# A change to a kernel

A Trainium2 kernel in Tile. Each change is traced through the code before it is run; then its result is given, and at the end why.

## The inputs

From the reference program:

~~~python
kernel_name = 'mk_prb_d1_jaxref_r8_d2275f'
_drawn_inputs = setup_inputs
def setup_inputs(seed: int=0):
    np.random.seed(seed)
    _w = jnp.asarray
    def _L0_attn_setup():
        import jax, jax.numpy as jnp
        import numpy as np
        B, S, E, H = (2, 256, 128, 8)
        DH = E // H
        F = DH // 2
        key = jax.random.key(seed)
        ks = jax.random.split(key, 7)
        sc = E ** (-0.5)
        return {'x': jax.random.normal(ks[0], (B, S, E), dtype=jnp.float32), 'Wq': jax.random.normal(ks[1], (E, E), dtype=jnp.float32) * sc, 'Wk': jax.random.normal(ks[2], (E, E), dtype=jnp.float32) * sc, 'Wv': jax.random.normal(ks[3], (E, E), dtype=jnp.float32) * sc, 'norm_w': jnp.ones((H, DH), dtype=jnp.float32), 'Wo': jax.random.normal(ks[4], (E, E), dtype=jnp.float32) * sc, 'bo': jnp.zeros((E,), dtype=jnp.float32), 'diff_weight': jnp.float32(0.2)}
    _L0_attn_in = _L0_attn_setup()
    def _L0_ffn_setup():
        import jax, jax.numpy as jnp
        import numpy as np
        D_MODEL, FF_DIM = (128, 256)
        N_SHARED, N_ROUTED, TOP_K = (1, 8, 2)
        BATCH, SEQ = (2, 256)
        key = jax.random.key(seed)
        ks = jax.random.split(key, 8)
        init = lambda k, shape: jax.random.normal(k, shape, jnp.float32) * 0.02
        x = jax.random.normal(ks[0], (BATCH, SEQ, D_MODEL), jnp.float32)
        Wg = init(ks[1], (D_MODEL, N_ROUTED))
        Ws1 = init(ks[2], (D_MODEL, FF_DIM))
        Ws3 = init(ks[3], (D_MODEL, FF_DIM))
        Ws2 = init(ks[4], (FF_DIM, D_MODEL))
        We1 = init(ks[5], (N_ROUTED, D_MODEL, FF_DIM))
        We3 = init(ks[6], (N_ROUTED, D_MODEL, FF_DIM))
        We2 = init(ks[7], (N_ROUTED, FF_DIM, D_MODEL))
        return {'x': x, 'Wg': Wg, 'Ws1': Ws1, 'Ws3': Ws3, 'Ws2': Ws2, 'We1': We1, 'We3': We3, 'We2': We2}
    _L0_ffn_in = _L0_ffn_setup()
    _d = {'L0_attn_x': _L0_attn_in['x'], 'L0_attn_Wq': _L0_attn_in['Wq'], 'L0_attn_Wk': _L0_attn_in['Wk'], 'L0_attn_Wv': _L0_attn_in['Wv'], 'L0_attn_norm_w': _L0_attn_in['norm_w'], 'L0_attn_Wo': _L0_attn_in['Wo'], 'L0_attn_bo': _L0_attn_in['bo'], 'L0_attn_diff_weight': _L0_attn_in['diff_weight'], 'L0_ffn_Wg': _L0_ffn_in['Wg'], 'L0_ffn_Ws1': _L0_ffn_in['Ws1'], 'L0_ffn_Ws3': _L0_ffn_in['Ws3'], 'L0_ffn_Ws2': _L0_ffn_in['Ws2'], 'L0_ffn_We1': _L0_ffn_in['We1'], 'L0_ffn_We3': _L0_ffn_in['We3'], 'L0_ffn_We2': _L0_ffn_in['We2']}
    _x0 = _d['L0_attn_x']
    _d['L0_attn_x'] = jax.random.normal(jax.random.fold_in(jax.random.key(seed), 1), (8, 512, 128), dtype=_x0.dtype)
    del _x0
    return _d
def setup_inputs(seed=0):
    import zlib
    import numpy as np
    out = dict(_drawn_inputs(seed))
    spreads = {'L0_attn_norm_w': (1.0, 0.2), 'L0_attn_bo': (0.0, 0.1)}
    factors = {'L0_ffn_Wg': 8.0,
     'L0_ffn_Ws1': 8.0,
     'L0_ffn_Ws3': 8.0,
     'L0_ffn_Ws2': 8.0,
     'L0_ffn_We1': 8.0,
     'L0_ffn_We3': 8.0,
     'L0_ffn_We2': 8.0}
    for name, (base, spread) in spreads.items():
        noise = np.random.default_rng([zlib.crc32(name.encode()), seed]).standard_normal(out[name].shape)
        drawn = base * np.exp(spread * noise) if base else spread * noise
        out[name] = jnp.asarray(drawn.astype(out[name].dtype))
    for name, factor in factors.items():
        out[name] = (out[name] * factor).astype(out[name].dtype)
    return out
~~~

## The kernel

This version passes the check below. Parts that the changes do not touch are left out, as marked.

~~~python
from contextlib import ExitStack
import concourse.bass as bass
import concourse.tile as tile
from concourse import mybir
from concourse.ap import dram_disjoint_views
from concourse.masks import make_identity, make_upper_triangular
from concourse._compat import with_exitstack
F32 = mybir.dt.float32
F32R = mybir.dt.float32r
I32 = mybir.dt.int32
AF = mybir.ActivationFunctionType
ALU = mybir.AluOpType
AX = mybir.AxisListType
PSUM = bass.MemoryType.PSUM
P = 128
H, DH, F = 8, 16, 8
LN_EPS = 1e-05
RMS_EPS = 1.1920928955078125e-07
TOP_K, N_SHARED = 2, 1
# ... lines 20 to 43 left out
):
    nc = tc.nc
    B, S, E = x.shape
    NT = S // P
    NE, _, FF = We1.shape
    NF = FF // P
    OUT_SCALE = 0.5 / (N_SHARED + TOP_K)
    TILES = B * NT
    BLOCKS = TOP_K * TILES + NE
    QUAD = 4
    QUADS = BLOCKS // QUAD
    assert BLOCKS % QUAD == 0
    const = ctx.enter_context(tc.tile_pool(name="const", bufs=1))
    p1 = ctx.enter_context(tc.tile_pool(name="p1", bufs=1))
    p2 = ctx.enter_context(tc.tile_pool(name="p2", bufs=2))
    p3 = ctx.enter_context(tc.tile_pool(name="p3", bufs=3))
    p4 = ctx.enter_context(tc.tile_pool(name="p4", bufs=4))
    p8 = ctx.enter_context(tc.tile_pool(name="p8", bufs=8))
    p9 = ctx.enter_context(tc.tile_pool(name="p9", bufs=9))
    ps_1 = ctx.enter_context(tc.tile_pool(name="ps_1", bufs=1, space=PSUM))
    ps_3 = ctx.enter_context(tc.tile_pool(name="ps_3", bufs=3, space=PSUM))
    dram = ctx.enter_context(tc.tile_pool(name="dram", bufs=1, space=bass.MemoryType.DRAM))
    def small_psum(name):
        return ps_3.tile([P, S], F32, tag="mm", name=name)
# ... lines 68 to 72 left out
    w_raw = const.tile([P, 4, E], F32, name="w_raw")
# ... lines 74 to 77 left out
    ident = const.tile([P, P], F32, name="ident")
# ... lines 79 to 88 left out
    dw = const.tile([P, 1], F32, name="dw")
    nw = const.tile([P, 1], F32, name="nw")
    bo_b = const.tile([P, E], F32, name="bo_b")
    s1 = const.tile([P, FF], F32, name="s1")
    s3 = const.tile([P, FF], F32, name="s3")
    s2 = const.tile([P, NF, E], F32, name="s2")
    def later_loads():
        nc.sync.dma_start(
            out=noughts.rearrange("a (p e) -> (a p) e", e=2 * LONG // P), in_=zeros[:, : 2 * LONG // P]
        )
        nc.sync.dma_start(out=dw, in_=diff_weight.partition_broadcast(P))
        nc.sync.dma_start(out=nw, in_=norm_w.rearrange("h (e o) -> (h e) o", o=1))
        nc.sync.dma_start(out=bo_b, in_=bo.partition_broadcast(P))
        nc.sync.dma_start(out=s1, in_=Ws1)
        nc.sync.dma_start(out=s3, in_=Ws3)
        nc.sync.dma_start(out=s2, in_=Ws2.rearrange("(c p) d -> p c d", p=P))
        nc.sync.dma_start(out=results[TOP_K * T + BLOCKS * P :, :], in_=zeros[0:1, :])
    WIDE = 2 * FF + NF * E
# ... lines 107 to 112 left out
    qst = []
    kst = []
    for i in range(2):
        vals.append(const.tile([P, NT, H, 32], F32, name=f"vals{i}"))
        qst.append(const.tile([P, H, S], F32R, name=f"qst{i}"))
        kst.append(const.tile([P, H, S], F32R, name=f"kst{i}"))
    nc.vector.memset(kst[0].bitcast(F32), 1.0)
    nc.gpsimd.memset(qst[0].bitcast(F32), 0.0)
    def later_constants():
        nc.gpsimd.memset(ones, 1.0)
        for e in range(NE):
            nc.gpsimd.memset(rev[:, e : e + 1], float(NE - e))
        for v in vals:
            nc.gpsimd.memset(v, 1.0)
    state = {b: {} for b in range(B)}
    gate = const.tile([P, TILES, NE], F32, name="gate")
    def norm(b):
        xt = xn[b]
        stats = p2.tile([P, NT, 6], F32, tag="stats", name=f"stats_{b}")
        both = p2.tile([P, NT, 2], F32, tag="both", name=f"both_{b}")
        for t in range(NT):
            nc.vector.bn_stats(stats[:, t, :], xt[:, t, :])
        for t in range(NT):
            nc.vector.bn_aggr(both[:, t, :], stats[:, t, :])
        rstd = p2.tile([P, NT], F32, tag="rstd", name=f"rstd_{b}")
# ... lines 138 to 146 stand in the diff
    def keep_tokens(b):
        nc.sync.dma_start(
            out=tokens[b * S : (b + 1) * S, :].rearrange("(p t) e -> p t e", t=NT), in_=xn[b]
        )
    def turn(b):
        px = small_psum(f"px_{b}")
# ... lines 153 to 163 stand in the diff
                pg[:, i * NE : (i + 1) * NE], xnT[:, t * P : (t + 1) * P], wg, start=True, stop=True
            )
    share = const.tile([P, TOP_K, TILES], F32, name="share")
    weights_at = const.tile([P, BLOCKS], mybir.dt.uint32, name="weights_at")
    tokens_at = const.tile([P, BLOCKS], mybir.dt.uint32, name="tokens_at")
    results_at = const.tile([P, BLOCKS], mybir.dt.uint32, name="results_at")
    slot_share = const.tile([P, BLOCKS], F32, name="slot_share")
    def route():
        numbers, row, own, spare = (counted[n] for n in ("numbers", "row", "own", "spare"))
        wide = [P, TILES, NE]
# ... lines 174 to 179 stand in the diff
        picked = temp("picked", [P, TOP_K, TILES, NE])
        first = temp("first", [P, TILES])
        left = gate
        for k in range(TOP_K):
            top = share[:, k, :]
            nc.vector.tensor_reduce(top, left, AX.X, ALU.max)
            nc.vector.tensor_tensor(at, left, top.unsqueeze(2).to_broadcast(wide), ALU.is_equal)
            nc.vector.tensor_tensor(at, at, rev.unsqueeze(1).to_broadcast(wide), ALU.mult)
            nc.vector.tensor_reduce(first, at, AX.X, ALU.max)
            nc.vector.tensor_tensor(
                picked[:, k], at, first.unsqueeze(2).to_broadcast(wide), ALU.is_equal
            )
# ... lines 192 to 204 stand in the diff
        for k in range(TOP_K):
# ... lines 206 to 212 stand in the diff
        )
        ends = p2.tile([P, NE, TILES], F32, tag="h", name="ends")
        nc.vector.tensor_tensor_scan(
# ... lines 216 to 219 left out
            ALU.mult,
            ALU.add,
# ... lines 222 to 227 left out
        steps = temp("steps", [P, TILES])
        nc.vector.tensor_scalar(steps, numbers[:, :TILES], float(P), None, ALU.mult)
        full = rest.rearrange("p t e -> p (t e)").rearrange("p (e t) -> p e t", e=NE)
        nc.vector.tensor_tensor(
            full,
            count.unsqueeze(2).to_broadcast([P, NE, TILES]),
            steps.unsqueeze(1).to_broadcast([P, NE, TILES]),
            ALU.is_gt,
        )
        used = temp("used", [P, NE])
# ... lines 238 to 244 stand in the diff
            numbers[:, :BLOCKS].unsqueeze(2).to_broadcast([P, BLOCKS, NE - 1]),
            behind[:, : NE - 1].unsqueeze(1).to_broadcast([P, BLOCKS, NE - 1]),
            ALU.is_ge,
        )
        owner = temp("owner", [P, BLOCKS])
        nc.vector.tensor_reduce(owner, past, AX.X, ALU.add)
        nc.vector.tensor_scalar(owner, owner, float(P), row, ALU.mult, ALU.add)
        nc.vector.tensor_copy(weights_at, owner)
        nc.vector.tensor_tensor(behind, behind, used, ALU.subtract)
        nc.vector.scalar_tensor_tensor(behind, behind, float(P), begin, ALU.mult, ALU.subtract)
        nc.vector.tensor_tensor(
            counts, counts, behind.unsqueeze(2).to_broadcast([P, NE, TILES]), ALU.add
        )
        nc.vector.tensor_tensor(
            at,
            counts.rearrange("p e t -> p t e"),
# ... lines 261 to 266 stand in the diff
            nc.vector.tensor_copy(place[:, k, :], first)
        part = const.tile([P, TOP_K, TILES], I32, name="part")
        nc.vector.tensor_scalar(part, place, 7, None, ALU.logical_shift_right)
        block = temp("block", [P, TOP_K, TILES])
        nc.vector.tensor_copy(block, part)
# ... lines 272 to 278 stand in the diff
        size = [P, GROUP, BLOCKS]
        begun = 0
        def count_in(here, what):
            nonlocal begun
            for t in range(GROUP):
                nc.tensor.matmul(
                    pi[:, : 2 * BLOCKS],
                    here[:, t, :],
                    what[:, t].rearrange("p i j -> p (i j)"),
                    start=(begun == 0),
# ... lines 289 to 296 stand in the diff
                here,
                numbers[:, :P].unsqueeze(1).to_broadcast([P, GROUP, P]),
                inner[:, k, gs].unsqueeze(2).to_broadcast([P, GROUP, P]),
                ALU.is_equal,
            )
            what = p2.tile([P, GROUP, 2, BLOCKS], F32, tag="h", name=f"what_{k}_{g}")
            nc.vector.tensor_tensor(
                what[:, :, 1],
                numbers[:, :BLOCKS].unsqueeze(1).to_broadcast(size),
                block[:, k, gs].unsqueeze(2).to_broadcast(size),
                ALU.is_equal,
            )
            for i, v in enumerate((own, share)):
                nc.vector.tensor_tensor(
                    what[:, :, i],
                    what[:, :, 1],
# ... lines 313 to 341 stand in the diff
        other = temp("other", [P, BLOCKS])
        nc.vector.tensor_scalar(other, mine, float(T), float(-T), ALU.is_gt, ALU.mult)
        nc.vector.scalar_tensor_tensor(other, mine, -1.0, other, ALU.add, ALU.add)
        nc.vector.tensor_scalar(tokens_at, other, 0.0, None, ALU.max)
# ... lines 346 to 354 stand in the diff
        wide = experts.rearrange("(e p) f -> e p f", p=P)
        for c in range(NF):
            nc.gpsimd.dma_start(
                out=wide[:, :, 2 * FF + c * E : 2 * FF + (c + 1) * E],
                in_=We2[:, c * P : (c + 1) * P, :],
            )
    def fetch(q):
        xq = p2.tile([P, QUAD, E], F32, tag="xq", name=f"xq_{q}")
# ... lines 363 to 368 stand in the diff
                out=xq[:, n, :],
                out_offset=None,
                in_=tokens[:, :],
                in_offset=bass.IndirectOffsetOnAxis(ap=tokens_at[:, j : j + 1], axis=0),
            )
            nc.gpsimd.indirect_dma_start(
                out=w,
                out_offset=None,
                in_=experts[:, :],
# ... lines 378 to 415 stand in the diff
            for c in range(NF):
                f = 2 * FF + c * E
# ... lines 418 to 423 stand in the diff
            nc.scalar.activation(
                y[:, n, :],
                py[:, n * P : (n + 1) * P],
                AF.Identity,
# ... lines 428 to 439 stand in the diff
                out_offset=bass.IndirectOffsetOnAxis(ap=results_at[:, j : j + 1], axis=0),
# ... lines 441 to 447 stand in the diff
        if st["sums"] == 2:
            nc.sync.dma_start(out=out[b].rearrange("(p t) e -> p t e", t=NT), in_=st["r"])
            del state[b]
# ... lines 451 to 459 stand in the diff
            y = p2.tile([P, NT, E], F32, tag="xq" if k else "y", name=f"ym_{b}_{k}")
# ... lines 461 to 486 stand in the diff
                nc.sync.dma_start(
                    out=q[64 * half + SHIFT : 64 * half + SHIFT + 2]
                    .bitcast(F32)
                    .rearrange("p u s -> p (u s)"),
                    in_=noughts,
                )
        for part, i in ((0, 0), (0, 1), (1, 0), (1, 1)):
            dst = (q, k)[i]
            for s in range(2):
                row_of = (2 * part + s, part + 2 * s)[i]
                for half in range(2):
# ... lines 498 to 507 stand in the diff
                xnT[:, t * P : (t + 1) * P],
                w_t[:, 0, :],
# ... lines 510 to 520 stand in the diff
        most = p2.tile([P, NT, 2, 2], F32, tag="most", name=f"most_{b}_{w}")
        for u in range(2):
            for t in range(NT):
                free = (b, w) == (0, 0) or (b, w, u) == (0, 1, 0)
                tag = "sc" if free and t % 2 else "mx"
                sc = ps_1.tile([P, 2, S], F32, tag=tag, name=f"mx_{b}_{w}_{u}_{t}")
# ... lines 527 to 534 left out
                nc.vector.tensor_reduce(most[:, t, u, :], sc, AX.X, ALU.max, negate=True)
                yield
        parts = p2.tile([P, 2, 2, 2, NT], F32, tag="parts", name=f"parts_{b}_{w}")
        for i in range(2):
            m = most[:, :, :, i].rearrange("p t u -> p u t")
            nc.vector.tensor_copy(parts[:, i, 0].bitcast(F32R), m)
            nc.vector.tensor_tensor(parts[:, i, 1], m, parts[:, i, 0], ALU.subtract)
        n = 2 * 2 * 2 * NT
# ... lines 543 to 551 stand in the diff
            nc.sync.dma_start(
# ... lines 553 to 559 stand in the diff
            nc.tensor.matmul(
                sc[:, i, :],
                kst[b % 2][ROWS[i], 2 * w + u, c * P : (c + 1) * P],
                qst[b % 2][ROWS[i], 2 * w + u, :],
                start=True,
                stop=True,
            )
        pe = p4.tile([P, 2, S], F32, tag="pe", name=f"pe_{b}_{w}_{c}_{u}")
        nc.scalar.activation(pe, sc, AF.Exp, scale=F**-0.5)
        return pe
    def weigh(b, w, c, pes):
        st = state[b]
        if c == 0:
            st["av"] = ps_1.tile([P, S], F32, tag="av", name=f"av_{b}_{w}")
        for u in range(2):
            for i in range(2):
                g = 2 * u + i
                nc.tensor.matmul(
                    st["av"][32 * g : 32 * g + 32, :],
                    vals[b % 2][:, c, 2 * w + u, :],
                    pes[u][:, i, :],
                    start=(c == 0),
                    stop=(c == NT - 1),
# ... lines 583 to 617 stand in the diff
        )
        half = on.rearrange("p (t u i) e -> p t u i e", u=2, i=2)
# ... lines 620 to 685 stand in the diff
    before = const.tile([P, P], F32, name="before")
    counted = {}
    def count_up():
        make_upper_triangular(nc, before, diag=False)
        for name, shape, pattern, base, step in (
            ("numbers", [P, P], [[1, P]], 0, 0),
            ("row", [P, 1], [[1, 1]], 0, 1),
            ("own", [P, TOP_K, TILES], [[T, TOP_K], [S, B], [1, NT]], 1, NT),
            ("spare", [P, BLOCKS], [[P, BLOCKS]], TOP_K * T + 1, 1),
        ):
            whole = const.tile(shape, I32, name=f"{name}_i")
            nc.gpsimd.iota(whole, pattern, base=base, channel_multiplier=step)
            t = counted[name] = const.tile(shape, F32, name=name)
            nc.gpsimd.tensor_copy(t, whole)
    tiles = iter([(b, w, n) for b in range(B) for w in range(4) for n in range(8)])
    streams = {}
    def next_maxima(n):
        for _ in range(n):
            found = next(tiles, None)
            if found is None:
                return
            b, w, k = found
            if k == 0:
                streams[b, w] = maxima(b, w)
# ... lines 710 to 797 stand in the diff
    "L0_attn_Wk",
    "L0_attn_Wv",
# ... lines 800 to 812 left out
def kernel(**inputs):
# ... lines 814 to 820 left out
    for name in _INS:
        a = _np.ascontiguousarray(inputs[name])
        arrays[f"in_{name}_dram"] = a
        args.append(
            nc.dram_tensor(
# ... lines 826 to 828 left out
    for i, (shape, dtype) in enumerate(_OUTS):
        dt = _mybir.dt.from_np(_np.dtype(dtype))
        args.append(nc.dram_tensor(f"out_{i}_dram", shape, dt, kind="ExternalOutput").ap())
# ... lines 832 to 836 left out
~~~

## The check

Each version is built for the chip and then run in the instruction-level simulator with its race detector on. The run must end, and the outputs must be finite and agree with the reference within bounds. A version can fail by a data race, a semaphore race, a deadlock, NaN or inf, wrong values, a read of memory that it has not written, or a refusal by the build. The simulator fills memory that was never written with NaN and refuses most reads of bytes that still belong to an earlier tile. Tile gives a tile its slot at its first write; tiles of one tag take their slots in the order in which the code first writes them, while other ready work may be reordered; a deadlock over slots is found when the kernel is built. The race detector takes semaphore waits and drains, with what follows from them, as order. Queue order serves between TensorE's matmuls and transposes, except in the row-tile case below; on another engine it does not order a compute instruction's write after an earlier compute instruction's read, whatever the distance. It also counts as data races, when nothing orders them, two engines on one PSUM bank and 32-partition quadrant, reads included; two matmuls from different row tiles of one tiling mode into one bank and quadrant; and two Pool instructions in which different Q7 cores both read or both write the same 16 partitions, the cores being counted from each operand's start partition. A wait on an engine's compute instruction covers its earlier compute instructions. Most reads of SBUF or PSUM bytes last written under another tensor's name are refused, padding included.

## Change 1, to the kernel above

~~~diff
--- before.py
+++ after.py
@@ -138,9 +138,8 @@
         nc.vector.tensor_scalar(rstd, both[:, :, 1], LN_EPS, None, ALU.add)
         nc.gpsimd.tensor_tensor(rstd, rstd, minus_half, ALU.pow)
         yield
-        engine = nc.gpsimd if b in (3, 6) else nc.vector
-        for t in range(NT):
-            engine.tensor_scalar(
+        for t in range(NT):
+            nc.vector.tensor_scalar(
                 xt[:, t, :], xt[:, t, :], both[:, t, 0:1], rstd[:, t : t + 1], ALU.subtract, ALU.mult
             )
         yield
@@ -153,11 +152,9 @@
         for t in range(NT):
             nc.tensor.transpose(px[:, t * P : (t + 1) * P], xn[b][:, t, :], ident)
         xnT = p3.tile([P, S], F32, tag="xnT", name=f"xnT_{b}")
-        nc.scalar.copy(xnT, px)
-        return xnT
+        return xnT, px
     pg = ps_1.tile([P, TILES * NE], F32, tag="av", name="pg")
-    def gates(b):
-        xnT = state[b]["xnT"] if b == 0 else turn(b)
+    def gates(b, xnT):
         for t in range(NT):
             i = b * NT + t
             nc.tensor.matmul(
@@ -174,6 +171,8 @@
         def temp(name, shape=wide):
             return const.tile(shape, F32, name=name)
         place = const.tile([P, TOP_K, TILES], I32, name="place")
+        yield 0, 0
+        yield "late"
         nc.vector.tensor_scalar(gate, gate, 1.0, None, ALU.add)
         nc.vector.reciprocal(gate, gate)
         rest, at = temp("rest"), temp("at")
@@ -192,13 +191,16 @@
             if k == 0:
                 nc.vector.scalar_tensor_tensor(rest, picked[:, 0], -2.0, gate, ALU.mult, ALU.add)
                 left = rest
+                yield 0, 0
+                yield "late"
         nc.vector.tensor_tensor(at, picked[:, 0], picked[:, 1], ALU.add)
-        yield
+        yield 0.9, 1
         flat = at.rearrange("p t e -> p (t e)")
         pc = small_psum("pc")
         n = TILES * NE
         nc.tensor.matmul(pc[:, :n], before, flat, start=True, stop=True)
         nc.tensor.matmul(pc[:, n : 2 * n], ones[:, :P], flat, start=True, stop=True)
+        yield "soon"
         total = temp("total", [P, TILES])
         nc.vector.tensor_tensor(total, share[:, 0, :], share[:, 1, :], ALU.add)
         nc.vector.reciprocal(total, total)
@@ -206,7 +208,7 @@
             nc.vector.scalar_tensor_tensor(
                 share[:, k, :], share[:, k, :], OUT_SCALE, total, ALU.mult, ALU.mult
             )
-        yield
+        yield "late"
         counts = temp("counts", [P, NE, TILES])
         nc.vector.tensor_copy(
             counts, pc[:, n : 2 * n].rearrange("p (t e) -> p e t", e=NE)
@@ -238,7 +240,8 @@
         nc.vector.tensor_reduce(used, full, AX.X, ALU.add)
         behind = temp("behind", [P, NE])
         nc.vector.tensor_tensor_scan(behind, ones[:, :NE], used, 0.0, ALU.mult, ALU.add)
-        yield
+        yield 0, 0
+        yield "late"
         past = p2.tile([P, BLOCKS, NE - 1], F32, tag="th", name="past")
         nc.vector.tensor_tensor(
             past,
@@ -261,6 +264,8 @@
             pc[:, :n].rearrange("p (t e) -> p t e", e=NE),
             ALU.add,
         )
+        yield 0, 0
+        yield "late"
         for k in range(TOP_K):
             nc.vector.tensor_tensor(picked[:, k], picked[:, k], at, ALU.mult)
             nc.vector.tensor_reduce(first, picked[:, k], AX.X, ALU.add)
@@ -272,7 +277,6 @@
         nc.vector.tensor_scalar(part, place, P - 1, None, ALU.bitwise_and)
         inner = temp("inner", [P, TOP_K, TILES])
         nc.vector.tensor_copy(inner, part)
-        yield
         pi = small_psum("pi")
         GROUP = 4
         groups = [(k, g) for k in range(TOP_K) for g in range(0, TILES, GROUP)]
@@ -289,8 +293,7 @@
                     stop=(begun == TOP_K * TILES - 1),
                 )
                 begun += 1
-        aside = []
-        for n, (k, g) in enumerate(groups[:-3]):
+        def ones_of(k, g):
             gs = slice(g, g + GROUP)
             here = p2.tile([P, GROUP, P], F32, tag="th", name=f"here_{k}_{g}")
             nc.vector.tensor_tensor(
@@ -313,29 +316,38 @@
                     v[:, k, gs].unsqueeze(2).to_broadcast(size),
                     ALU.mult,
                 )
-            count_in(here, what)
-            if n % 4 == 3 and aside:
-                count_in(*aside.pop())
-            if n % 4 == 0 and n // 4 < 3:
-                k, g = groups[-1 - n // 4]
-                here = p1.tile([P, GROUP, P], F32, tag="oT", name=f"here_{k}_{g}")
-                what = p1.tile([P, GROUP, 2, BLOCKS], F32, tag="sq", name=f"what_{k}_{g}")
-                for t in range(GROUP):
-                    at_t = slice(g + t, g + t + 1)
+            return here, what
+        def ones_aside(k, g):
+            here = p1.tile([P, GROUP, P], F32, tag="oT", name=f"here_{k}_{g}")
+            what = p1.tile([P, GROUP, 2, BLOCKS], F32, tag="sq", name=f"what_{k}_{g}")
+            for t in range(GROUP):
+                at_t = slice(g + t, g + t + 1)
+                nc.gpsimd.tensor_scalar(
+                    here[:, t, :], numbers, inner[:, k, at_t], None, ALU.is_equal
+                )
+                for i, v in enumerate((own, share)):
                     nc.gpsimd.tensor_scalar(
-                        here[:, t, :], numbers, inner[:, k, at_t], None, ALU.is_equal
+                        what[:, t, i],
+                        numbers[:, :BLOCKS],
+                        block[:, k, at_t],
+                        v[:, k, at_t],
+                        ALU.is_equal,
+                        ALU.mult,
                     )
-                    for i, v in enumerate((own, share)):
-                        nc.gpsimd.tensor_scalar(
-                            what[:, t, i],
-                            numbers[:, :BLOCKS],
-                            block[:, k, at_t],
-                            v[:, k, at_t],
-                            ALU.is_equal,
-                            ALU.mult,
-                        )
-                aside.append((here, what))
-            yield
+            return here, what
+        ready = []
+        aside = []
+        pairs = [groups[i : i + 5] for i in range(0, len(groups), 5)]
+        for some in pairs:
+            aside.append(ones_aside(*some[0]))
+            for group in some[1:]:
+                ready.append(ones_of(*group))
+                yield 0.5, 0
+                count_in(*ready.pop(0))
+                yield "late"
+            yield 0.5, 0
+            count_in(*aside.pop(0))
+            yield "late"
         nc.vector.tensor_copy(slot_share, pi[:, BLOCKS : 2 * BLOCKS])
         mine = temp("mine", [P, BLOCKS])
         nc.vector.tensor_copy(mine, pi[:, :BLOCKS])
@@ -346,9 +358,9 @@
         nc.vector.tensor_scalar(other, mine, 0.5, None, ALU.is_lt)
         nc.vector.tensor_tensor(other, other, spare, ALU.mult)
         nc.vector.scalar_tensor_tensor(results_at, mine, -1.0, other, ALU.add, ALU.add)
-        yield
     blocks, done = {}, {}
     results_of = []
+    stored = set()
     def prepare_dram():
         nc.gpsimd.dma_start(out=experts[:, 0:FF], in_=We1.rearrange("e p f -> (e p) f"))
         nc.gpsimd.dma_start(out=experts[:, FF : 2 * FF], in_=We3.rearrange("e p f -> (e p) f"))
@@ -363,6 +375,8 @@
         ws = []
         blocks[q] = xq, ws
         for n in range(QUAD):
+            yield 0, 0
+            yield "late"
             w = p8.tile([P, WIDE], F32, tag="w", name=f"w_{q}_{n}")
             j = q * QUAD + n
             nc.gpsimd.indirect_dma_start(
@@ -378,38 +392,42 @@
                 in_offset=bass.IndirectOffsetOnAxis(ap=weights_at[:, j : j + 1], axis=0),
             )
             ws.append(w)
-            yield
-    def swiglu(ph, pl, tag, name):
+    def swiglu(products, tag, name):
+        yield 1.75, 2
+        ph, pl = products()
+        yield "soon"
         th = p2.tile([P, S], F32, tag="th", name=f"th_{name}")
         nc.scalar.activation(th, ph, AF.Tanh, scale=0.5)
+        nc.vector.scalar_tensor_tensor(th, th, 1.0, ph, ALU.add, ALU.mult)
+        yield "late"
         h = p2.tile([P, S], F32, tag=tag, name=f"h_{name}")
-        nc.vector.scalar_tensor_tensor(th, th, 1.0, ph, ALU.add, ALU.mult)
         nc.vector.tensor_tensor(h, th, pl, ALU.mult)
         return h
     def expert(q):
+        yield 0.45, 1
         xq, ws = blocks.pop(q)
         px = small_psum(f"pxq_{q}")
         for n in range(QUAD):
             nc.tensor.transpose(px[:, n * P : (n + 1) * P], xq[:, n, :], ident)
+        yield "late"
         xT = p2.tile([P, S], F32, tag="xT", name=f"xT_{q}")
         nc.scalar.copy(xT, px)
-        yield
         hs = []
         for c in range(NF):
-            pair = []
-            for i in range(2):
-                ph = small_psum(f"ph_{q}_{c}_{i}")
-                for n in range(QUAD):
-                    ns = slice(n * P, (n + 1) * P)
-                    f = i * FF + c * P
-                    nc.tensor.matmul(
-                        ph[:, ns], ws[n][:, f : f + P], xT[:, ns], start=True, stop=True
-                    )
-                pair.append(ph)
-                if i == 0:
-                    yield
-            hs.append(swiglu(*pair, "h", f"{q}_{c}"))
-            yield
+            def products():
+                pair = []
+                for i in range(2):
+                    ph = small_psum(f"ph_{q}_{c}_{i}")
+                    for n in range(QUAD):
+                        ns = slice(n * P, (n + 1) * P)
+                        f = i * FF + c * P
+                        nc.tensor.matmul(
+                            ph[:, ns], ws[n][:, f : f + P], xT[:, ns], start=True, stop=True
+                        )
+                    pair.append(ph)
+                return pair
+            hs.append((yield from swiglu(products, "h", f"{q}_{c}")))
+        yield 1.8, 1
         py = small_psum(f"py_{q}")
         for n in range(QUAD):
             ns = slice(n * P, (n + 1) * P)
@@ -418,6 +436,7 @@
                 nc.tensor.matmul(
                     py[:, ns], hs[c][:, ns], ws[n][:, f : f + E], start=(c == 0), stop=(c == NF - 1)
                 )
+        yield "late"
         y = p2.tile([P, QUAD, E], F32, tag="y", name=f"y_{q}")
         for n in range(QUAD):
             j = q * QUAD + n
@@ -428,12 +447,15 @@
                 scale=slot_share[:, j : j + 1],
             )
         done[q] = y
-        yield
     def store(q):
-        y = done.pop(q)
         if not results_of:
             results_of.extend(dram_disjoint_views(results[:, :], BLOCKS))
         for n in range(QUAD):
+            yield 0, 0
+            yield "late"
+            y = done[q]
+            if n == QUAD - 1:
+                stored.add(q)
             j = q * QUAD + n
             nc.gpsimd.indirect_dma_start(
                 out=results_of[j],
@@ -441,7 +463,6 @@
                 in_=y[:, n, :],
                 in_offset=None,
             )
-            yield
     def settle(b):
         st = state[b]
         st["sums"] = st.get("sums", 0) + 1
@@ -451,9 +472,13 @@
     def residual(b):
         st = state[b]
         r = st["r"] = load_x(b, "r")
+        yield 0, 0
+        yield "late"
         nc.gpsimd.tensor_tensor(r, r, bo_b.unsqueeze(1).to_broadcast([P, NT, E]), ALU.add)
-        yield
     def combine(b):
+        ys = []
+        yield 0, 0
+        yield "late"
         r = state[b]["r"]
         for k in range(TOP_K):
             at = k * T + b * S
@@ -461,26 +486,33 @@
             nc.sync.dma_start(
                 out=y, in_=results[at : at + S, :].rearrange("(p t) e -> p t e", t=NT)
             )
-            nc.gpsimd.tensor_tensor(r, r, y, ALU.add)
-            yield
+            ys.append(y)
+        yield 0, 0
+        yield "late"
+        for y in ys:
+            nc.vector.tensor_tensor(r, r, y, ALU.add)
         settle(b)
     def prepare(b):
         st = state[b]
-        xnT = st["xnT"] = turn(b)
-        yield
+        yield 0.45, 1
+        xnT, px = turn(b)
+        st["xnT"] = xnT
+        yield "late"
+        nc.scalar.copy(xnT, px)
+        yield 1.75, 2
+        pqs = [small_psum(f"pq_{b}_{i}") for i in range(2)]
         for i in range(2):
-            pq = small_psum(f"pq_{b}_{i}")
             nc.tensor.matmul(
-                pq, w_c[:, i].rearrange("p i f u -> p (i f u)"), xnT, start=True, stop=True
-            )
+                pqs[i], w_c[:, i].rearrange("p i f u -> p (i f u)"), xnT, start=True, stop=True
+            )
+        parts = []
+        for i in range(2):
+            yield ("soon", "late")[i]
             upper = p1.tile([P, S], F32R, tag=f"upper{i}", name=f"upper_{b}_{i}")
-            nc.scalar.copy(upper, pq)
+            nc.scalar.copy(upper, pqs[i])
             lower = p1.tile([P, S], F32R, tag=f"lower{i}", name=f"lower_{b}_{i}")
-            nc.vector.tensor_tensor(lower, pq, upper.bitcast(F32), ALU.subtract)
-            st[i] = upper, lower
-            yield
-    def place_rows(b):
-        st = state[b]
+            nc.vector.tensor_tensor(lower, pqs[i], upper.bitcast(F32), ALU.subtract)
+            parts.append((upper, lower))
         q, k = qst[b % 2], kst[b % 2]
         if b > 1:
             for half in range(2):
@@ -498,10 +530,10 @@
                     queue = nc.scalar if b == 0 and (part, i) == (0, 1) else nc.sync
                     queue.dma_start(
                         out=dst[64 * half + row_of : 64 * half + STACK : 4].bitcast(F32),
-                        in_=st[i][part][64 * half : 64 * half + 64, :].bitcast(F32),
+                        in_=parts[i][part][64 * half : 64 * half + 64, :].bitcast(F32),
                     )
+        yield 0.9, 1
         pv = small_psum(f"pv_{b}")
-        xnT = st["xnT"]
         for t in range(NT):
             nc.tensor.matmul(
                 pv[:, t * P : (t + 1) * P],
@@ -510,11 +542,11 @@
                 start=True,
                 stop=True,
             )
+        yield "late"
         nc.scalar.copy(
             vals[b % 2].rearrange("p t h e -> p (t h) e")[:, :, 0:DH],
             pv.rearrange("p (n e) -> p n e", e=DH),
         )
-        yield
     ROWS = [slice(WHOLE * i, WHOLE * (i + 1)) for i in range(2)]
     def maxima(b, w):
         q, k = qst[b % 2], kst[b % 2]
@@ -543,9 +575,11 @@
         state[b]["parts", w] = parts.rearrange("p i l u t -> p (i l u t)"), n
     def shift(b, w):
         q = qst[b % 2]
+        yield 0.25, 1
         parts, n = state[b].pop(("parts", w))
         pm = small_psum(f"pm_{b}_{w}")
         nc.tensor.transpose(pm[:n, :P], parts, ident)
+        yield "late"
         rows = p2.tile([n, P], F32, tag="rows", name=f"rows_{b}_{w}")
         nc.scalar.copy(rows, pm[:n, :P])
         for i in range(2):
@@ -553,7 +587,6 @@
                 out=q[64 * i + SHIFT : 64 * i + SHIFT + 2, 2 * w : 2 * w + 2, :].bitcast(F32),
                 in_=rows[n // 2 * i : n // 2 * (i + 1), :],
             )
-        yield
     def scores(b, w, c, u):
         sc = ps_1.tile([P, 2, S], F32, tag="sc", name=f"sc_{b}_{w}_{c}_{u}")
         for i in range(2):
@@ -583,35 +616,36 @@
                 )
         if c == NT - 1:
             ov = st["ov", w] = p2.tile([P, S], F32, tag="ov", name=f"ov_{b}_{w}")
-            nc.scalar.copy(ov, st["av"])
+            nc.scalar.activation(ov, st["av"], AF.Identity, scale=sides)
     def shared(b):
         st = state[b]
-        st["h"] = []
+        hs = []
         for c in range(NF):
-            fs = slice(c * P, (c + 1) * P)
-            pair = []
-            for i, w in enumerate((s1, s3)):
-                ph = small_psum(f"ps_{b}_{c}_{i}")
-                nc.tensor.matmul(ph, w[:, fs], st["xnT"], start=True, stop=True)
-                pair.append(ph)
-                if i == 0:
-                    yield
-            st["h"].append(swiglu(*pair, "hs", f"s_{b}_{c}"))
-            yield
+            def products():
+                pair = []
+                for i, w in enumerate((s1, s3)):
+                    ph = small_psum(f"ps_{b}_{c}_{i}")
+                    nc.tensor.matmul(
+                        ph, w[:, c * P : (c + 1) * P], st["xnT"], start=True, stop=True
+                    )
+                    pair.append(ph)
+                return pair
+            hs.append((yield from swiglu(products, "hs", f"s_{b}_{c}")))
+        st["h"] = hs
     def fold(b, w):
         st = state[b]
+        yield 0.45, 1
         if w == 0:
             st["o"] = p2.tile([P, NT, H, DH], F32, tag="o", name=f"o_{b}")
         ov = st.pop(("ov", w))
         po = small_psum(f"po_{b}_{w}")
         for t in range(NT):
             nc.tensor.transpose(po[:, t * P : (t + 1) * P], ov[:, t * P : (t + 1) * P], ident)
+        yield "late"
         pn = po.rearrange("p (n r) -> p n r", r=32)
         n = 4 * NT
         rec = p2.tile([P, n], F32, tag="rec", name=f"rec_{b}_{w}")
         nc.vector.reciprocal(rec, pn[:, :, DH])
-        odd = rec.rearrange("p (n i) -> p n i", i=2)[:, :, 1]
-        nc.vector.tensor_scalar(odd, odd, neg_dw, None, ALU.mult)
         on = p2.tile([P, n, DH], F32, tag="on", name=f"on_{b}_{w}")
         nc.vector.tensor_tensor(
             on, pn[:, :, 0:DH], rec.unsqueeze(2).to_broadcast([P, n, DH]), ALU.mult
@@ -620,66 +654,82 @@
         nc.gpsimd.tensor_tensor(
             st["o"][:, :, 2 * w : 2 * w + 2, :], half[:, :, :, 0], half[:, :, :, 1], ALU.add
         )
-        yield
+        st["folds"] = st.get("folds", 0) + 1
     def conclude(b):
         st = state[b]
+        yield 0, 0
+        yield "late"
         o = st["o"].rearrange("p t h e -> p t (h e)")
         sq = p1.tile([P, NT, E], F32, tag="sq", name=f"sq_{b}")
-        nc.gpsimd.tensor_tensor(sq, o, o, ALU.mult)
         rms = p2.tile([P, NT], F32, tag="rms", name=f"rms_{b}")
-        nc.vector.tensor_reduce(rms, sq, AX.X, ALU.add)
+        for t in range(NT):
+            nc.scalar.activation(sq[:, t, :], o[:, t, :], AF.Square, accum_out=rms[:, t : t + 1])
         nc.vector.tensor_scalar(rms, rms, 1.0 / E, RMS_EPS, ALU.mult, ALU.add)
         nc.gpsimd.tensor_tensor(rms, rms, minus_half, ALU.pow)
-        nc.vector.tensor_tensor(o, o, rms.unsqueeze(2).to_broadcast([P, NT, E]), ALU.mult)
-        yield
+        yield 0, 0
+        yield "late"
+        for t in range(NT):
+            nc.scalar.activation(o[:, t, :], o[:, t, :], AF.Identity, scale=rms[:, t : t + 1])
+        yield 0.45, 1
         pn = small_psum(f"pn_{b}")
         for t in range(NT):
             nc.tensor.transpose(pn[:, t * P : (t + 1) * P], o[:, t, :], ident)
+        yield "late"
         oT = p1.tile([P, S], F32, tag="oT", name=f"oT_{b}")
         nc.scalar.activation(oT, pn, AF.Identity, scale=nw_s)
-        yield
+        yield 2.7, 1
         pz = small_psum(f"pz_{b}")
         h0, h1 = st["h"]
         for t in range(NT):
             ts = slice(t * P, (t + 1) * P)
             for i, (left, right) in enumerate(((h0, s2[:, 0, :]), (h1, s2[:, 1, :]), (oT, w_t[:, 1, :]))):
                 nc.tensor.matmul(pz[:, ts], left[:, ts], right, start=(i == 0), stop=(i == 2))
+        yield "late"
         r = st["r"]
         nc.vector.tensor_tensor(r, pz.rearrange("p (t e) -> p t e", e=E), r, ALU.add)
         settle(b)
-        yield
     STEPS = 4 * NT
-    ROW = 2 * STEPS
+    AHEAD = 12
+    MIX = 26
+    EACH = 5.2
+    ROOM = 1.85
+    BANKS = 3
     jobs = []
-    def job(first, last, steps, part):
-        jobs.append([first, last, steps, 0, part])
-    AHEAD = 12
-    MIX = 24
-    EACH = 12
-    job(1, 17, 5 + 13 + 1, route())
+    class Job:
+        def __init__(self, first, last, pieces, part, ready):
+            self.first, self.last, self.left, self.part, self.ready = first, last, pieces, part, ready
+            self.next = None
+        def go(self):
+            self.next = next(self.part, None)
+            if not isinstance(self.next, str):
+                self.left -= 1
+    def job(first, last, pieces, part, ready=None):
+        jobs.append(Job(first, last, pieces, part, ready or (lambda: True)))
+    job(0, 23, 22, route())
     for b in range(B):
-        at = ROW * b
+        at = STEPS * b
+        st = state[b]
         if b == 1:
-            job(2, 8, 3, prepare(b))
-            job(8, 9, 1, place_rows(b))
+            job(0, 6, 3, prepare(b))
         elif b > 1:
-            job(at - 48, at - 32, 3, prepare(b))
-            job(at - 30, at - 29, 1, place_rows(b))
-        job(at + 14, at + 18, 4, shared(b))
-        job(at + 5, at + 6, 1, residual(b))
+            job(at - 16, at - 10, 3, prepare(b))
+        job(at + 6, at + 17, 2, shared(b))
+        job(at + 3, at + 4, 1, residual(b))
         for w in range(4):
-            job(at + 8 * w + 10, at + 8 * w + 12, 1, fold(b, w))
+            job(at + 4 * w + 5, at + 4 * w + 6, 1, fold(b, w), lambda st=st, w=w: ("ov", w) in st)
             if b or w:
-                job(at + 8 * w - 3, at + 8 * w - 2, 1, shift(b, w))
-        job(at + 37, at + 44, 3, conclude(b))
+                job(
+                    at + 4 * w - 2, at + 4 * w - 2, 1, shift(b, w), lambda st=st, w=w: ("parts", w) in st
+                )
+        job(at + 18, at + 24, 4, conclude(b), lambda st=st: st.get("folds") == 4 and "h" in st)
     for q in range(QUADS):
-        at = MIX + EACH * q
-        job(max(at - EACH, 18), at - 2, QUAD, fetch(q))
-        job(at, at + EACH, 6, expert(q))
-        job(at + EACH, at + 2 * EACH - 4 if q < QUADS - 1 else at + EACH + 1, QUAD, store(q))
+        at = int(MIX + EACH * q)
+        job(at - 4, at - 1, QUAD, fetch(q))
+        job(at, at + 6, 4, expert(q), lambda q=q: len(blocks.get(q, ((), ()))[1]) == QUAD)
+        job(at + 5, at + 8, QUAD, store(q), lambda q=q: q in done)
     for b in range(B):
-        at = MIX + EACH * QUADS + 1 + 2 * b
-        job(at, at + 2, 2, combine(b))
+        at = int(MIX + EACH * QUADS + 5)
+        job(at, at + b + 1, 2, combine(b), lambda: stored == set(range(QUADS)))
     def run(part):
         for _ in part:
             pass
@@ -710,88 +760,110 @@
             next(streams[b, w])
             if k == 7:
                 run(streams.pop((b, w)))
-    with tc.manual_schedule(engines={mybir.EngineType.PE, mybir.EngineType.Pool}):
-        with tc.manual_schedule():
-            norms = {b: norm(b) for b in range(B)}
-            next(norms[0])
-            pw = small_psum("pw")
-            for i in range(4):
-                nc.tensor.transpose(pw[:, i * P : (i + 1) * P], w_raw[:, i, :], ident)
-            w_c = const.tile([P, 2, 2, F, H], F32, name="w_c")
-            for i in range(2):
-                nc.vector.tensor_copy(
-                    w_c[:, i],
-                    pw[:, i * P : (i + 1) * P].rearrange("p (u i f) -> p i f u", i=2, f=F),
-                )
-            w_t = const.tile([P, 2, E], F32, name="w_t")
-            nc.scalar.copy(w_t.rearrange("p i e -> p (i e)"), pw[:, 2 * P :])
-            run(norms[0])
-            first = prepare(0)
-            next(first)
-            next(norms[1])
-            later_constants()
-            run(first)
-            run(place_rows(0))
-            later_loads()
-            run(norms[1])
-            gates(0)
-            gates(1)
-            for b in range(2, 6):
-                next(norms[b])
-                if b > 2:
-                    run(norms[b - 1])
-                    gates(b - 1)
-            count_up()
-            for b in (5, 6, 7):
-                next_maxima(2)
-                if b < 7:
-                    next(norms[b + 1])
-                run(norms[b])
-                gates(b)
-            next_maxima(2)
-            run(shift(0, 0))
-            nc.scalar.activation(gate.rearrange("p t e -> p (t e)"), pg, AF.Exp, scale=-1.0)
-            for b in range(B):
-                keep_tokens(b)
-            prepare_dram()
-            next_maxima(AHEAD - 8)
-            neg_dw = const.tile([P, 1], F32, name="neg_dw")
-            nc.vector.tensor_scalar(neg_dw, dw, -1.0, None, ALU.mult)
-            keep = const.tile([P, 1], F32, name="keep")
-            nc.vector.tensor_scalar(keep, dw, -1.0, 1.0, ALU.mult, ALU.add)
-            nw_s = const.tile([P, 1], F32, name="nw_s")
-            nc.vector.tensor_scalar(nw_s, nw, keep, None, ALU.mult)
-            nc.gpsimd.tensor_scalar(bo_b, bo_b, keep, None, ALU.mult)
-            nc.gpsimd.tensor_scalar(s2, s2, OUT_SCALE, None, ALU.mult)
-            nc.gpsimd.memset(qst[1].bitcast(F32), 0.0)
-            nc.gpsimd.memset(kst[1].bitcast(F32), 1.0)
-        last = None
-        half = 0
-        pes = []
-        end = ROW * B + 2
-        while half < end or jobs:
-            step, second_half = divmod(half, 2)
-            if step < STEPS * B:
-                b, r = divmod(step, STEPS)
-                w, c = divmod(r, NT)
-                pes.append(scores(b, w, c, second_half))
-            next_maxima(1)
-            if second_half:
-                if last is not None:
-                    weigh(*last)
-                last = (b, w, c, pes) if pes else None
-                pes = []
-            for j in sorted(jobs, key=lambda j: j[0]):
-                if half < j[0]:
+    with tc.manual_schedule():
+        norms = {b: norm(b) for b in range(B)}
+        next(norms[0])
+        pw = small_psum("pw")
+        for i in range(4):
+            nc.tensor.transpose(pw[:, i * P : (i + 1) * P], w_raw[:, i, :], ident)
+        w_c = const.tile([P, 2, 2, F, H], F32, name="w_c")
+        for i in range(2):
+            nc.vector.tensor_copy(
+                w_c[:, i],
+                pw[:, i * P : (i + 1) * P].rearrange("p (u i f) -> p i f u", i=2, f=F),
+            )
+        w_t = const.tile([P, 2, E], F32, name="w_t")
+        nc.scalar.copy(w_t.rearrange("p i e -> p (i e)"), pw[:, 2 * P :])
+        run(norms[0])
+        first = prepare(0)
+        next(first)
+        next(first)
+        next(first)
+        next(norms[1])
+        next(first)
+        later_constants()
+        run(norms[1])
+        px = {1: turn(1)}
+        next(norms[2])
+        next(first)
+        next(first)
+        run(norms[2])
+        run(first)
+        later_loads()
+        count_up()
+        gates(0, state[0]["xnT"])
+        for b in range(1, B):
+            xnT, p = px.pop(b)
+            nc.scalar.copy(xnT, p)
+            if b + 2 < B:
+                next(norms[b + 2])
+            if b + 1 < B:
+                px[b + 1] = turn(b + 1)
+            if b + 2 < B:
+                run(norms[b + 2])
+            gates(b, xnT)
+        nc.scalar.activation(gate.rearrange("p t e -> p (t e)"), pg, AF.Exp, scale=-1.0)
+        next_maxima(8)
+        run(shift(0, 0))
+        for b in range(B):
+            keep_tokens(b)
+        sides = const.tile([P, 1], F32, name="sides")
+        nc.vector.memset(sides, 1.0)
+        for i in (32, 96):
+            nc.vector.tensor_scalar(sides[i : i + DH], dw[i : i + DH], -1.0, None, ALU.mult)
+        keep = const.tile([P, 1], F32, name="keep")
+        nc.vector.tensor_scalar(keep, dw, -1.0, 1.0, ALU.mult, ALU.add)
+        nw_s = const.tile([P, 1], F32, name="nw_s")
+        nc.vector.tensor_scalar(nw_s, nw, keep, None, ALU.mult)
+        nc.gpsimd.tensor_scalar(bo_b, bo_b, keep, None, ALU.mult)
+        nc.gpsimd.tensor_scalar(s2, s2, OUT_SCALE, None, ALU.mult)
+        nc.gpsimd.memset(qst[1].bitcast(F32), 0.0)
+        nc.gpsimd.memset(kst[1].bitcast(F32), 1.0)
+        prepare_dram()
+        next_maxima(AHEAD - 8)
+        def pieces(step):
+            room, banks = ROOM, BANKS - (step < 24)
+            begun = []
+            for j in sorted(jobs, key=lambda j: (j.last - j.left, j.first)):
+                if step < j.first or (j.next is None and not j.ready()):
                     continue
-                due = j[2] if half >= j[1] - 1 else -(-j[2] * (half + 1 - j[0]) // (j[1] - j[0]))
-                while j[3] < due:
-                    next(j[4], None)
-                    j[3] += 1
-                if j[3] == j[2]:
-                    run(j[4])
-                    jobs.remove(j)
-            half += 1
+                j.next = j.next or next(j.part)
+                cost, need = j.next
+                urgent = step > j.last - j.left
+                if need > banks or (cost > room and not (urgent and begun == [])):
+                    if cost == 0 or not urgent or need > banks or cost > room + 0.6:
+                        continue
+                j.go()
+                room -= cost
+                banks -= need
+                begun.append(j)
+            return begun
+        def follow(begun, when):
+            for j in begun:
+                if j.next == when:
+                    j.go()
+                    if j.next is None:
+                        jobs.remove(j)
+        total = STEPS * B
+        pes = last = None
+        step = 0
+        while step < total + 1 or jobs:
+            for second_half in range(2):
+                if step < total:
+                    b, r = divmod(step, STEPS)
+                    w, c = divmod(r, NT)
+                    pe = scores(b, w, c, second_half)
+                    pes = [pe] if not second_half else pes + [pe]
+                next_maxima(1)
+                if not second_half:
+                    begun = pieces(step)
+                    follow(begun, "soon")
+                else:
+                    follow(begun, "late")
+                    if last is not None:
+                        weigh(*last)
+                    last = (b, w, c, pes) if step < total else None
+            step += 1
 _INS = [
     "L0_attn_x",
     "L0_attn_Wq",
~~~

### Trace

1. Hunks in order.
- `norm`: always VectorE.
- `turn`/`gates`: `turn` returns `xnT, px`; the copy moves to the caller (tags `mm`, `xnT`).
- `route`: yields become `(cost, banks)` pairs and "soon"/"late". The grouping becomes `pairs`, with asides in `p1` tags `oT` and `sq`.
- `fetch`, `swiglu`, `expert`, `store`, `residual`, `combine`, `prepare`, `shift`, `shared`, `fold`: rewritten as costed pieces. `place_rows` merges into `prepare`; `sides` scales `ov`.
- `conclude`: ScalarE `AF.Square` with `accum_out` replaces GpSimd and `tensor_reduce`; still tag `sq`.
- `Job`/`job`: new windows, in steps.
- Driver: all of it, loop included, inside `with tc.manual_schedule():` without an `engines=` restriction; `pieces` and `follow` pick work greedily.

2. Sizes: NT=4, TILES=32, BLOCKS=72, QUADS=18, STEPS=16. PSUM: `mm` 3 banks, `av` 1, `sc` 2 and `mx` 2 (each [P,2,512] F32), 8 in all.

3. Prologue `mm` use: `pw`, `px_0`, `pq_0_0`, `pq_0_1`, `px_1`, `pv_0`. Is each evacuation issued before a fourth tile needs its bank? `pq_0_1` takes `pw`'s bank after the `w_c`/`w_t` copies. `px_1` takes `px_0`'s after `nc.scalar.copy(xnT, px)`. `pv_0` follows `upper`/`lower` of i=0. From b=1 on, `nc.scalar.copy(xnT, p)` precedes the next but one `turn`. No blockage there.

4. `xnT` has three slots. `xnT_0` lives until `shared(0)`, while the others for b=1..7 are transient, each dying at `gates(b, xnT)`. Slots come from a free pool, so two remain for the transients.

5. `sides`: memset 1.0, then rows 32..47 and 96..111 become -dw. Row 16 within each 32-row group keeps 1, so the denominator row DH survives and the odd value rows are scaled. This matches the removed `odd` scaling. Starts 32 and 96 on input and output agree.

6. ScalarE `Square` and `Identity` read SBUF with [P,1] accumulator or scale operands, forms that the ACTIVATE description admits. Each t has its own `rms` column.

7. Is a `shift` late for its scores? `maxima` has made 12+2s+1 tiles by `pieces(s)`. For window W, `shift` begins at 4W-2, when 8W+9 tiles exist against 8W+8 needed. At steps 2, 6, 10, 14 and 18 it fits, by steps 9 and 10 below.

8. Single-slot `p1` tags are the next suspicion. `what = p1.tile(..., tag="sq")` in `ones_aside` and `sq = p1.tile(..., tag="sq")` in `conclude` share one slot (`p1` has `bufs=1`). Can `conclude(0)` write `sq_0` before the code reaches the read of a live aside? `pairs` splits 16 groups into 5, 5, 5, 1. Route pieces are #0–#4, then #5–#8 ready groups and #9 aside; #10–#13 and #14 aside; #15–#18 and #19 aside; #20 aside. The third aside `what` is written after the "late" of #14 and read by `count_in(*aside.pop(0))` in #19.

9. Scheduler by hand, room 1.85, two banks below step 24. The sort key is (last-left, first). Route's key begins at 23-22=1 and rises by one per piece.
- Step 0: route #0; prepare(1) 0.45.
- Step 1: route #1; prepare(1) 1.75, two banks.
- Step 2: shift(0,1) 0.25, route #2 at 0.9; prepare(1) finds no bank.
- Step 3: residual(0), route #3, prepare(1) 0.9.
- Step 4: route #4. Step 5: fold(0,0), route #5.
- Steps 6–14: route runs each step at 0.5. `shared(0)` (key 17-2=15, cost 1.75) sorts behind route and sees at most 1.35. At step 14 route's key is (15,0) against (15,6). Route #14 goes at step 14.

10. Does route keep one piece per step?
- Step 15: `shared(0)` key 15 precedes route key 16. Cost 1.75 and two banks fit, leaving 0.1. Route needs 0.5 and `step > j.last - j.left` is 15>16, false, so `continue`: route slips.
- Step 16: route (16,0) first, #15; `shared(0)` needs 1.75 of 1.35, not urgent; prepare(2) 0.45.
- Step 17: `shared(0)` key 16 goes; route key 17 has 0.1 room and 17>17 is false, a second slip. fold(0,3) finds no bank.
- Step 18: route #16, fold(0,3), shift(1,1). The fold's "late" makes `folds` 4; "h" was set in step 17.
- Step 19: route #17 (key 18), residual(1), prepare(2) refused (1.75 of 1.35). `conclude(0)`: first=18, ready now, cost 0, so it begins.

11. So at the "late" of step 19 `nc.scalar.activation(sq[:, t, :], ..., AF.Square, ...)` is issued. Its slot belongs to the third aside's `what`, whose reader is route #19. #18 can come no earlier than step 20 and #19 no earlier than step 21.

12. Could PE simply run on to #19 while ScalarE waits? At step 20, first half, `scores` writes `sc` after exp(19,1), which precedes the Square in ScalarE's order, so this runs. Its own exp(20,0), `nc.scalar.activation(pe, sc, AF.Exp, ...)`, stands behind the Square. At step 20, second half, `scores` writes `sc` again: `ps_1` has one slot for that tag, so it waits for exp(20,0). Route #19's matmuls on PE stand behind those scores. The Trainium skill calls ScalarE's queue strict FIFO and says matmuls start and complete in program order.

13. The cycle: ScalarE Square of `sq_0` waits for PE count_in #19; that stands behind PE scores(20,1), which waits for ScalarE exp(20,0), behind the Square. Could reordering break it? The outer `manual_schedule(engines={PE, Pool})` formerly left ScalarE free in the loop. Now the loop is under `manual_schedule()` without that restriction, so ScalarE too keeps code order. Tag order also puts `sq_0` after the third `what`, whose last read does not move.

14. Had there been no slip, #19 would have run in step 19's first half, ahead of the Square. The two slips at steps 15 and 17 make the hazard real.

15. Other places: `oT_0` comes in a later piece of `conclude`, behind the same stall. `combine` waits on `stored`, added just before the last scatter of a quad; its reads are traced after all scatters. Each `swiglu` frees its two banks by "late". None ranks ahead.

16. Weighing: values and operands look sound. The slot cycle over tag `sq` follows from the arithmetic of the new scheduler and is met when the kernel is built. The one reserve is that `manual_schedule()` is read as covering every engine. The forecast is a deadlock.

Verdict before the run: it deadlocks (chance of passing: 8 in 100).

### Result

The version deadlocked.

~~~text
DeadlockException: Deadlock detected!
Tile sq_0_1390 (needed by I-1392, InstActivation from kernel.py::666) is waiting for a slot of tag 'sq' of pool 'p1' (bufs=1); all of that tag's slots are held by what_1_8_1178.
Tile sc_1_1_0_1_1415 (needed by I-1416, InstMatmult from kernel.py::593) is waiting for a slot of tag 'sc' of pool 'ps_1' (bufs=1); all of that tag's slots are held by sc_1_1_0_0_1402.
If the tiles on a line above must be live at the same time, raise bufs= for their tag or give some of them another tag.
  line 904, in kernel: with _tile.TileContext(nc) as tc:
~~~

## Trying a fix

Steps 8 to 11 found this fault: `sq_0`, the `AF.Square` output, needs the only `sq` slot, held by `what_1_8`, the third aside. Both aside tiles move to tag `w`, whose own tiles begin only after `route` has ended.

~~~diff
--- before.py
+++ after.py
@@ -319,6 +319,6 @@
             return here, what
         def ones_aside(k, g):
-            here = p1.tile([P, GROUP, P], F32, tag="oT", name=f"here_{k}_{g}")
-            what = p1.tile([P, GROUP, 2, BLOCKS], F32, tag="sq", name=f"what_{k}_{g}")
+            here = p8.tile([P, GROUP, P], F32, tag="w", name=f"here_{k}_{g}")
+            what = p8.tile([P, GROUP, 2, BLOCKS], F32, tag="w", name=f"what_{k}_{g}")
             for t in range(GROUP):
                 at_t = slice(g + t, g + t + 1)
~~~

The asides take 2048 and 2304 bytes per partition against 3072 for a `w` tile, so no slot grows, and eight slots hold them easily. By the scheduler's arithmetic route ends at the late part of step 22, just ahead of `fetch(0)`. `sq` and `oT` then belong to `conclude` alone. The remaining risk is a second fault in the new schedule, such as late experts, shifts or combines, which the early deadlock hid. Chance of passing: 66 in 100.

The patched version gave wrong values.

~~~text
output 0 (8, 512, 128): relative error 7.583e-02 (under 2e-2 is asked for); farthest at (4, 192, 44): -2.868939161300659 for -0.5214419960975647
~~~

### A second try, on top of the first

The slot deadlock is gone, so the first cause held; a fault behind it now shows as wrong values, with no race named. `pieces` is greedy and full, so deadlines slip. Recounted: at step 42 `fold(2, 1)` takes the last bank before `shift(2, 3)`, first due then; at step 43 `conclude(1)` goes first at 2.7, leaving -0.85, and 0.25 exceeds -0.85 + 0.6. Step 44 scores window (2, 3) before its shift lands, so its chunks mix two shifts; later batches, 4 included, likely slip alike. `prepare(b)` has the same slip: from step 16b-6 `maxima(b)` reads its rows, yet it competes with late experts. Both need keys ahead of backlog; `prepare(2)` stays gentler beside `route`. The slots of `hs`, `xq` and `w` need their readers first.

~~~diff
--- before.py
+++ after.py
@@ -713,6 +713,12 @@
             job(0, 6, 3, prepare(b))
         elif b > 1:
-            job(at - 16, at - 10, 3, prepare(b))
-        job(at + 6, at + 17, 2, shared(b))
+            job(at - 16, at - 12 if b == 2 else at - 17, 3, prepare(b))
+        job(
+            at + 6,
+            at + 17,
+            2,
+            shared(b),
+            lambda past=state.get(b - 1): past is None or "sums" in past,
+        )
         job(at + 3, at + 4, 1, residual(b))
         for w in range(4):
@@ -720,10 +726,10 @@
             if b or w:
                 job(
-                    at + 4 * w - 2, at + 4 * w - 2, 1, shift(b, w), lambda st=st, w=w: ("parts", w) in st
+                    at + 4 * w - 2, at + 4 * w - 14, 1, shift(b, w), lambda st=st, w=w: ("parts", w) in st
                 )
         job(at + 18, at + 24, 4, conclude(b), lambda st=st: st.get("folds") == 4 and "h" in st)
     for q in range(QUADS):
         at = int(MIX + EACH * q)
-        job(at - 4, at - 1, QUAD, fetch(q))
+        job(at - 4, at - 1, QUAD, fetch(q), lambda q=q: q < 2 or q - 2 in done)
         job(at, at + 6, 4, expert(q), lambda q=q: len(blocks.get(q, ((), ()))[1]) == QUAD)
         job(at + 5, at + 8, QUAD, store(q), lambda q=q: q in done)
~~~

Each shift now sorts first in the step where its parts are complete, two steps before its scores, and `prepare(b)` for b above 2 should finish by about step 16b-13. Route still ends at step 22, ahead of `fetch(0)`. Experts slip later, which the readiness tests on `shared` and `fetch` make safe for `hs`, `xq` and `w`. The risk is an order further on, not recounted, that blocks another slot, or a second source of wrong values. Chance of passing: 66 in 100.

The patched version passed the check.

The run confirms that no deadlock is left and that the values agree; the patched version was not run on a chip. The patch cures the faults. The tests on `shared` and `fetch` may order more than needed, giving up some early starts; no hunk of the second try ran alone. "`prepare(b)` has the same slip" is unproven: by recount `prepare(3)` made step 39 against 41. `fetch(0)` still has no test that `route` has ended.

## Why change 1 failed

The first fault rests on Tile's rule that a slot is released only after all accesses to its tile. The message shows the slot still held, but does not state the rule. The kernel before the change shared both tags too. There `job(1, 17, 5 + 13 + 1, route())` ended route well before `conclude(0)` could start at half 37.

The second fault is one of values. The second message gives only the values; that `shift(2, 3)` comes after the first scores of its window is a count over the printed scheduler. Softmax cancels a shift only if every chunk of a window uses the same one. Tile keeps the dependencies in the order in which the code issues them, so a `shift` issued after the first scores becomes an ordered write after a read. That is no race and no unwritten read, since `q` holds earlier bytes, and only the comparison with the reference can object.

Before the change, `job(at + 8 * w - 3, at + 8 * w - 2, 1, shift(b, w))` with the `due` count forced the piece in its half, three halves before its scores, whatever else ran. In `pieces`, `last` is only a sort key and a test for urgency, which room and banks can still overrule.

On a chip. The build stops while the instructions are being ordered, so no program exists and nothing reaches a chip.

The trace in hindsight. Steps 8 to 12 decided the deadlock and hold. Step 13 rested on a reading of `manual_schedule()` whose code is not printed; the first message fits that reading.

What the trace left open is the later schedule. Step 7 checked that `shift` fits only up to step 18, and step 15 looked for slot trouble, not for missed deadlines. Step 16 took the values as sound, which the run after the first try did not bear out. The loads add up to the warning: an expert costs 5.75 per 5.2 steps, about 17.7 per 16 steps, and a batch's other pieces cost about 12.55, together above the 29.6 that `ROOM` gives. Backlog was therefore to be expected.

The passing run of the patched version supports the operands and values of steps 5 and 6. It does not show which of its changed job lines were needed.

To carry over. When a change replaces fixed job windows by a cost-driven picker, recompute by hand, for each tag whose slots can all be taken, when the last reader of the tile that holds a slot is issued against the write that needs the slot, and follow what each engine's kept order puts between them. Then add up the load, and check that each piece with a deadline, such as a write that later scores read, still lands in time once there is a backlog.
